# A change to a kernel

A Trainium2 kernel in raw Bass. Each change is traced through the code before it is run; then its result is given, and at the end why.

## The inputs

From the reference program:

~~~python
kernel_name = 'mk_gnn_resnorm_d4_gnn_r8_37c6e9'
~~~

The reference program's inputs, by name, type and shape:

~~~text
x: float32 [6250, 64]
src: int32 [200000]
dst: int32 [200000]
L0_gnn_W: float32 [64, 64]
L0_gnn_b: float32 [64]
L1_gnn_U: float32 [64, 64]
L1_gnn_V: float32 [64, 64]
L2_gnn_W: float32 [64, 128]
L2_gnn_b: float32 [64]
L3_gnn_W1: float32 [128, 64]
L3_gnn_b1: float32 [64]
L3_gnn_W2: float32 [64, 64]
L3_gnn_b2: float32 [64]
L3_gnn_Wg: float32 [64, 64]
L3_gnn_bg: float32 [64]
~~~

## The kernel

This version passes the check below. Parts that the changes do not touch are left out, as marked.

~~~python
from contextlib import ExitStack
import numpy as np
import concourse.bass as bass
from concourse import mybir
from concourse.alu_op_type import AluOpType as ALU
ACT = mybir.ActivationFunctionType
F32 = mybir.dt.float32
BF16 = mybir.dt.bfloat16
I32 = mybir.dt.int32
U16 = mybir.dt.uint16
AX_X = mybir.AxisListType.X
P = 128
NODES = 6250
EDGES = 200000
D = 64
EPS = 1e-5
NT = -(-NODES // P)
NTP = NT + NT % 2
EG = -(-NTP // 8)
FULL = NODES // P
REST = NODES - FULL * P
ID_BITS = 13
LOG = 18
COLS = (1 << LOG) // P
COL_BITS = LOG - 7
ONE_BITS = 0x40000000
KEY_MASK = (1 << (2 * ID_BITS)) - 1
SENTINEL = float(np.uint32(ONE_BITS | KEY_MASK).view(np.float32))
EP = 125
EC = EDGES // EP
assert EP * EC == EDGES and EDGES < 1 << LOG and NODES < 1 << ID_BITS
LEVELS = 3
MCOLS = NT * P
PART = [0, 32, NT]
HEAD = 4
SLOTS = 5
ROUNDS = NTP // SLOTS
assert SLOTS * ROUNDS == NTP and PART[1] == 8 * HEAD
HEAD_AT = [0, 1, 2, 3, 4, 5, ROUNDS]
TAIL_AT = [0, 1, 2, 3, 4, ROUNDS]
MTILES = LEVELS * NTP
ROOT = [0, 32, NTP]
CHUNKS = -(-EDGES // (P * 32)) * 32
ROWS = (1 << LOG) // P
WIN = 448
WPT = MCOLS // WIN
assert WIN * WPT == MCOLS
WINDOWS = NTP * WPT
RINGW = 7
PACK = 4
assert WPT % RINGW == 0
NI = -(-(-(-EDGES // P) + WINDOWS) // 16) * 16
NIB = -(-NI // P)
NIP = NIB * P
WB = -(-WINDOWS // P)
HOTS = 16
FILLS = -(-NIP // 512)
LO = 64
NLO, NHI = LO + 1, MCOLS // LO + 1
TRIO = 3
STEPS = 522
ROW_LEN = STEPS * P
STEP_COLS = 29
PIECES = STEPS // STEP_COLS
assert PIECES * STEP_COLS == STEPS and TRIO * ROW_LEN >= EDGES
TCOLS = TRIO * (NLO + NHI)
SHARES = [280, 22, 26, 23, 26, 27, 26, 32, 28, 32]
G = 4
GROUPS = -(-EDGES // (P * G))
ITEMS = GROUPS + NT - 1
ITEMS += (-ITEMS) % 4
ITEM_BLOCKS = -(-ITEMS // P)
ITEMS_PAD = ITEM_BLOCKS * P
KEY_ROWS = (1 << LOG) // (P * G)
assert ITEMS_PAD <= KEY_ROWS
RING = 8
GLAG = 1
GR = -(-GROUPS // RING) * RING
SPAN = 7 * RING
HALF_SPAN = SPAN // 2
assert GR % SPAN == 0
def group_banks(layer, g):
    if g < HEAD:
        return 0, 2, 1
    return (7, 6, 4 + g % 2) if layer < 2 else (g % 2, 2, 4 + g % 2)
def sort_plan():
    steps, cur = [], 0
    def add(kind, **how):
        nonlocal cur
        steps.append(dict(how, kind=kind, src=cur, dst=1 - cur))
        cur = 1 - cur
    def col(bit):
        return bit - COL_BITS if bit >= COL_BITS else bit
    for k in range(1, COL_BITS):
        for j in range(k - 1, -1, -1):
# ... lines 96 to 99 left out
    for k in range(COL_BITS + 1, LOG + 1):
        add("turn", bit=None)
        for j in range(k - 1, 6, -1):
            add("stage", stride=col(j), direction=col(k) if k < LOG else None, unflip=(j == k - 1))
        add("turn", bit=k if k < LOG else None)
        for j in range(6, -1, -1):
            add("stage", stride=j, direction=None, unflip=False)
    return steps
def build_gnn(nc, x_in, src_in, dst_in, w0, b0, u1, v1, w2l, b2l, w1, b1, w2, b2, wg, bg, out):
# ... lines 109 to 112 left out
    adj = nc.dram_tensor("adjacency", [MTILES * P, MCOLS], BF16).ap()
    b_table = nc.dram_tensor("b_table", [NTP * P, D], F32).ap()
    src_rows = nc.dram_tensor("src_rows", [ITEMS_PAD, G * P], BF16).ap()
    dst_rows = nc.dram_tensor("dst_rows", [2, TRIO * ROW_LEN], BF16).ap()
    key_rows = nc.dram_tensor("key_rows", [KEY_ROWS, G * P], F32).ap()
    with ExitStack() as ctx:
        def sb(name, shape, dt):
            return ctx.enter_context(nc.sbuf_tensor(name, shape, dt))
        def sem(name):
            return ctx.enter_context(nc.semaphore(name))
# ... lines 123 to 159 left out
        def part(n):
            return region[:, n * COLS:(n + 1) * COLS]
# ... lines 162 to 169 left out
        def item_part(n):
            return region[:, 4 * COLS + n * NIP:4 * COLS + (n + 1) * NIP]
# ... lines 172 to 199 left out
        X = sb("X", [P, NTP, D], F32)
        AGG = sb("AGG", [P, NTP, D], F32)
# ... lines 202 to 236 left out
        spare = x3[:].rearrange("p a b -> p (a b)")[:, NTP * 3 * D:]
        at = 0
        def ring(count, size, dt):
            nonlocal at
            n = count * size * (2 if dt == F32 else 1)
            v = spare[:, at:at + n]
            at += n
            return (v.bitcast(F32) if dt == F32 else v).rearrange("p (s n) -> p s n", s=count)
        BGT = ring(RING, G * D, F32).rearrange("p s (j f) -> p s j f", j=G)
        BT = ring(4, G * D, F32)
        AT = ring(4, 3 * D, BF16)
        SROW = ring(4, G * P, BF16)
        OT = ring(2, G * P, BF16)
        OS = ring(4, G * P, F32).rearrange("p s (j n) -> p s j n", j=G)
        SG = ring(2, G * D, F32).rearrange("p s (j f) -> p s j f", j=G)
        MG = ring(2, G * (D + 1), F32).rearrange("p s (j f) -> p s j f", j=G)
        H = ring(2, G * P, F32)
        gidx = sb("gidx", [P, SPAN * G], I32)
        ps = ctx.enter_context(nc.psum_tensor("ps", [P, 8, 512], F32))
# ... lines 256 to 278 left out
        pair_product = sem("pair_product")
        pairT_copied = sem("pairT_copied")
        centred = sem("centred")
        total_zeroed = sem("total_zeroed")
        x2_ready = sem("x2_ready")
        weights_copied = sem("weights_copied")
        gate_weights = sem("gate_weights")
        gidx_ready = sem("gidx_ready")
        item_col = sem("item_col")
        keys_stored = sem("keys_stored")
        items_gathered = sem("items_gathered")
        items_turned = sem("items_turned")
        sorted_step = sem("sorted_step")
        half_sorted = sem("half_sorted")
        turned = sem("turned")
        turn_out = sem("turn_out")
        stored = [sem("stored0"), sem("stored1")]
        adj_done = sem("adj_done")
        tri_made = sem("tri_made")
        tri_in = sem("tri_in")
        parts_copied = sem("parts_copied")
        parts_out = sem("parts_out")
        piece_in = [sem(f"piece_in{n}") for n in range(3)]
        args_ready = sem("args_ready")
        signs_done = sem("signs_done")
        grid_added = sem("grid_added")
        grid_diff = sem("grid_diff")
        s_turned = sem("s_turned")
        s_copied = sem("s_copied")
        below_made = sem("below_made")
        below_used = sem("below_used")
        past_made = sem("past_made")
        past_used = sem("past_used")
        slots_turned = sem("slots_turned")
        tabs_in = sem("tabs_in")
        pairs_in = sem("pairs_in")
        pair_cleared = sem("pair_cleared")
        cols_turned = sem("cols_turned")
        cols_copied = sem("cols_copied")
        item_done = sem("item_done")
        evicted = sem("evicted")
        strip_out = sem("strip_out")
        heavy_hot = sem("heavy_hot")
        heavy_step = sem("heavy_step")
        heavy_split = sem("heavy_split")
        heavy_out = [sem("heavy_out0"), sem("heavy_out1")]
        hot_ready = sem("hot_ready")
        item_copied = sem("item_copied")
        rows_landed = [sem(f"rows_landed{n}") for n in range(SLOTS)]
        rows_free = sem("rows_free")
        tiles_split = sem("tiles_split")
        agg_ready = sem("agg_ready")
        table_out = sem("table_out")
        srows_out = sem("srows_out")
        srow_landed = [sem(f"srow_landed{n}") for n in range(4)]
        b_landed = [sem(f"b_landed{n}") for n in range(RING)]
        groups_landed = sem("groups_landed")
        group_uses = sem("group_uses")
        at_ready = sem("at_ready")
        b_copied = sem("b_copied")
        ot_ready = sem("ot_ready")
        os_ready = sem("os_ready")
        h_ps_ready = sem("h_ps_ready")
        rows_ready = sem("rows_ready")
        b_added = sem("b_added")
        turn_passed = sem("turn_passed")
        h_ready = sem("h_ready")
        g_ps_ready = sem("g_ps_ready")
        gate_ready = sem("gate_ready")
        gated_ready = sem("gated_ready")
        sum_ready = sem("sum_ready")
        sum_taken = sem("sum_taken")
        stored_out = sem("stored_out")
        mark = {}
        class Seq:
            def __init__(self, eng, s):
                self.eng, self.s, self.n = eng, s, 0
            def done(self, ins):
                self.n += 1
                ins.then_inc(self.s, 1)
                return self.n
            def link(self, ins):
                self.done(ins)
                self.eng.wait_ge(self.s, self.n)
            def mark(self, name, ins):
                mark[name] = self.done(ins)
        heavy_src, heavy_dst = hot_dst[:, 0, 0:P], hot_dst[:, 1, :]
        def bank_of(e, i):
            word = e.alloc_register("word")
            e.load(word, pack_tab[0:1, bass.ds(i >> 2, 1)])
            e.reg_alu(word, word, e.snap((i & 3) * 3), op=ALU.logical_shift_right)
            return e.snap(e.snap(word) & 7)
        block = ctx.enter_context(nc.Block())
        def repeat(col, n):
            return col.to_broadcast([col.shape[0], n])
        def over_f(v):
            return v.unsqueeze(2).to_broadcast([P, v.shape[1], D])
        @block.vector
        def _(e):
            q = Seq(e, dve)
            q.done(e.memset(wb[:], 0.0))
            q.done(e.memset(bg_sb[:], 0.0))
            q.done(e.memset(tri[:], 0.0))
            q.done(e.memset(ones[:], 1.0))
            q.done(e.memset(ones_b[:], 1.0))
            q.done(e.memset(zero_col[:], 0.0))
            q.done(e.memset(X[:, FULL:NTP, :], 0.0))
            q.done(e.memset(keys[1][:, EC:COLS], SENTINEL))
            q.mark("cleared", e.memset(keys[0], SENTINEL))
            e.wait_ge(consts, 18)
            for b in range(7):
                ins = e.tensor_scalar(part_i[:, b:b + 1], part_i[:, b:b + 1], b, 1,
                                      ALU.logical_shift_right, ALU.bitwise_and)
            q.link(ins)
            q.link(e.tensor_copy(sign[:], part_i[:, 0:7]))
            q.link(e.tensor_scalar(sign[:], sign[:], -2.0, 1.0, ALU.mult, ALU.add))
            q.done(e.tensor_copy(iota_f[:], iota_i[:]))
            q.done(e.tensor_copy(iota_b[:], iota_i[:]))
            q.done(e.tensor_copy(part_f[:], part_i[:, 7:8]))
            q.done(e.tensor_copy(ident_b[:], ident[:]))
            q.done(e.tensor_copy(win_f[:], win_p[:]))
            q.done(e.tensor_copy(tri_h, tri_f))
            q.done(e.tensor_scalar(tri_r, tri_i, -0.5, None, ALU.add))
            q.mark("tri", e.tensor_copy(step_up[:, LO:2 * LO], step_up[:, 0:LO]))
            q.link(e.memset(sel[:, :, 0], 1.0))
            for n, (group, scaled) in enumerate(((WPT, 9363), (RINGW, 18725))):
                t_f, t_i = item_w[:, 2 * n, 0:WB], item_w[:, 2 * n + 1, 0:WB].bitcast(I32)
                q.link(e.tensor_scalar(t_i, win_f[:], float(scaled), None, ALU.mult))
                q.link(e.tensor_scalar(t_i, t_i, 17, None, ALU.logical_shift_right))
                q.link(e.tensor_copy(t_f, t_i))
                q.done(e.scalar_tensor_tensor(out=sel[:, :, 1 + n], in0=t_f, scalar=float(group), in1=win_f[:],
# ... lines 410 to 436 left out
            for n, s in enumerate(plan):
# ... lines 438 to 442 left out
                if n and not turned_in:
                    e.wait_ge(sorted_step, stages[n])
                halves = 2 if turned_in or turned_next else 1
                for half in range(halves):
                    if turned_in:
# ... lines 448 to 455 left out
                    def view(t, high, down):
                        if ck is None:
                            return t.rearrange("p (a t c) -> p a t c", t=2, c=1 << cj)[:, :, high, :]
                        lo, hi = min(cj, ck), max(cj, ck)
                        w = t.rearrange("p (a t b u c) -> p a t b u c", t=2, u=2, c=1 << lo,
                                        b=1 << (hi - lo - 1))
                        return w[:, :, down, :, high, :] if ck > cj else w[:, :, high, :, down, :]
                    if s["kind"] == "sign":
                        c = s["bit"] - COL_BITS
                        ins = e.tensor_scalar(b, a, sign[:, c:c + 1], None, ALU.mult)
                    else:
                        for down in ((0,) if ck is None else (0, 1)):
                            for high in (0, 1):
                                op = ALU.min if high == down else ALU.max
                                if s["unflip"]:
                                    ins = e.scalar_tensor_tensor(out=view(b, high, down), in0=view(a, 1, down),
                                                                 scalar=-1.0, in1=view(a, 0, down),
                                                                 op0=ALU.mult, op1=op)
                                else:
                                    ins = e.tensor_tensor(view(b, high, down), view(a, 0, down),
                                                          view(a, 1, down), op)
# ... lines 477 to 480 left out
            S = keys[last % 2]
# ... lines 482 to 522 left out
            q.link(e.scalar_tensor_tensor(out=tops, in0=S, scalar=SENTINEL, in1=runs, op0=ALU.is_lt, op1=ALU.mult))
            q.mark("max_run", e.tensor_reduce(small[:, 6:7], tops, AX_X, ALU.max))
            e.wait_ge(slots_turned, 1)
            q.mark("tabs", e.tensor_copy(pack_rows[:], ps[0:NIB, 0, 0:P // PACK]))
# ... lines 527 to 537 left out
            e.wait_ge(longest_row, 1)
            q.link(e.tensor_reduce(srow[0:1, 0, 0:1], ps[0:1, 7, P:2 * P], AX_X, ALU.max))
            many = srow[0:1, 0, 1:2]
            q.link(e.tensor_scalar(many, srow[0:1, 0, 0:1], 128.0, None, ALU.is_gt))
# ... lines 542 to 637 left out
            def split(src, to, t0, t1, rest):
                v, parts = src[:, t0:t1, :], x3[:, to * NTP + t0:to * NTP + t1, :]
                q.link(e.tensor_copy(parts[:, :, 0:D], v))
                q.link(e.tensor_tensor(rest, v, parts[:, :, 0:D], ALU.subtract))
                q.link(e.tensor_copy(parts[:, :, D:2 * D], rest))
                q.link(e.tensor_tensor(rest, rest, parts[:, :, D:2 * D], ALU.subtract))
                q.link(e.tensor_copy(parts[:, :, 2 * D:], rest))
            def group_tiles(g):
                return 8 * g, min(8 * g + 8, NTP)
            def sum_rows(layer, g):
                t0, t1 = group_tiles(g)
                mean = stat[:, 0, t0:t1]
                e.wait_ge(dve, q.n)
                q.link(e.tensor_reduce(mean, X[:, t0:t1, :], AX_X, ALU.add))
                q.mark(f"mean{layer}_{g}", e.tensor_scalar(mean, mean, -1.0 / D, None, ALU.mult))
            def sum_squares(layer, g):
                t0, t1 = group_tiles(g)
                e.wait_ge(centred, 2 * (layer * EG + g) + 2)
                q.done(e.tensor_reduce(stat[:, 1, t0:t1], T1[:, t0:t1, :], AX_X, ALU.add))
            def variance(name, t0, t1):
                e.wait_ge(dve, q.n)
                q.mark(name, e.tensor_scalar(stat[:, 1, t0:t1], stat[:, 1, t0:t1], 1.0 / D, EPS, ALU.mult, ALU.add))
            def inverse_root(n, t0, t1):
                e.wait_ge(root_ready, n)
                q.link(e.reciprocal(stat[:, 0, t0:t1], stat[:, 2, t0:t1]))
            def normalise(t0, t1):
                return q.done(e.tensor_tensor(X[:, t0:t1, :], X[:, t0:t1, :], over_f(stat[:, 0, t0:t1]), ALU.mult))
            def split_group(layer, g):
                t0, t1 = group_tiles(g)
                if layer:
                    if t0 in ROOT:
                        inverse_root(2 * layer - 1 + ROOT.index(t0), t0, ROOT[ROOT.index(t0) + 1])
                    normalise(t0, t1)
                    e.wait_ge(dve, q.n)
                split(X if layer else T1, (layer + 1) % 2, t0, t1, AGG[:, t0:t1, :])
                e.sem_inc(tiles_split, t1 - t0)
            def take_sums(layer, g):
                t0, t1 = 8 * g, min(8 * g + 8, NT)
                if layer == 1:
                    q.done(e.tensor_copy(AGG[:, t0:t1, :], acc_ps[:, t0:t1, :]))
                else:
                    sc = scale[:, 0 if layer == 0 else 1, t0:t1]
                    q.done(e.tensor_tensor(AGG[:, t0:t1, :], acc_ps[:, t0:t1, :], over_f(sc), ALU.mult))
                mark[f"agg{layer}_{g}"] = q.n
            def b_bank(g):
                return 7 if g < 2 else 6 + g % 2
            def b_rows(g):
                t0, t1 = group_tiles(g)
                inverse_root(5 + g, t0, t1)
                e.wait_ge(pair_product, g + 1)
                q.mark(f"p_{g}", e.tensor_tensor(
                    AGG[:, t0:t1, :], ps[:, b_bank(g), 0:(t1 - t0) * D].rearrange("p (t f) -> p t f", f=D),
                    over_f(stat[:, 0, t0:t1]), ALU.mult))
            def finish_group(layer, g):
# ... lines 692 to 701 left out
                elif layer == 1:
                    q.done(e.scalar_tensor_tensor(out=xs, in0=o, scalar=0.0, in1=xs, op0=ALU.max, op1=ALU.add))
                else:
                    q.done(e.tensor_tensor(xs, o, T1[:, t0:t1, :], ALU.add))
                mark[f"out{layer}_{g}"] = q.n
# ... lines 707 to 722 left out
                                                    None, ALU.subtract))
            for layer in range(3):
                if layer == 2:
                    q.link(e.tensor_tensor(T1[:], X[:], bias[:, 1, :].unsqueeze(1).to_broadcast([P, NTP, D]), ALU.add))
                e.wait_ge(agg_ready, 2 * layer + 1)
                for g in range(HEAD):
                    take_sums(layer, g)
                for g in range(HEAD):
                    finish_group(layer, g)
                    if g >= 2:
                        sum_squares(layer, g - 2)
                        if layer == 2:
                            variance(f"var2_{g - 2}", *group_tiles(g - 2))
                    if layer == 2 and g >= 3:
                        b_rows(g - 3)
                if layer < 2:
                    sum_squares(layer, HEAD - 2)
                    sum_squares(layer, HEAD - 1)
                    variance(f"var{layer}_0", 0, ROOT[1])
                    for g in range(HEAD):
                        split_group(layer + 1, g)
                e.wait_ge(agg_ready, 2 * layer + 2)
                q.done(e.memset(AGG[:, NT:NTP, :], 0.0))
                for g in range(HEAD, EG):
                    take_sums(layer, g)
                for g in range(HEAD, EG):
                    finish_group(layer, g)
                    if layer == 2:
                        sum_squares(2, g - 2)
                        variance(f"var2_{g - 2}", *group_tiles(g - 2))
                        b_rows(g - 3)
                if layer < 2:
                    for g in range(HEAD, EG):
                        sum_squares(layer, g)
                    variance(f"var{layer}_1", ROOT[1], NTP)
                    for g in range(HEAD, EG):
                        split_group(layer + 1, g)
            for g in (EG - 2, EG - 1):
                sum_squares(2, g)
                variance(f"var2_{g}", *group_tiles(g))
                b_rows(g - 2)
            b_rows(EG - 2)
            b_rows(EG - 1)
            q.done(e.memset(MG[:, :, :, D:D + 1], 1.0))
            q.done(e.memset(H[D:D + 1, :, :], 1.0))
            for g in range(EG):
                t0, t1 = group_tiles(g)
                e.wait_ge(pair_product, EG + (g + 1 if g < 4 else min(g + 2, EG)))
                q.mark(f"a_{g}", e.tensor_tensor(
                    T1[:, t0:t1, :], ps[:, g % 4, 0:(t1 - t0) * D].rearrange("p (t f) -> p t f", f=D),
                    over_f(stat[:, 0, t0:t1]), ALU.mult))
                e.wait_ge(dve, q.n)
                split(T1, 0, t0, t1, rest_a[:, g % 2, 0:t1 - t0, :])
            mark["a_split"] = q.n
            def make_hot_t(i, rnd, s, first):
                e.wait_ge(srow_landed[s], 16 * rnd + 16)
                if not first:
                    e.wait_ge(rows_ready, i - 1)
                e.tensor_scalar(OT[:, s % 2, :], SROW[:, s, :], part_f[:, 0:1], None,
                                ALU.is_equal).then_inc(ot_ready, 1)
            def add_b(i, s):
                g = e.snap(e.value_load(group_tab[0:1, bass.ds(i, 1)], min_val=0, max_val=GROUPS))
                slot = e.snap(e.value_load(slot_tab[0:1, bass.ds(i, 1)], min_val=0, max_val=RING - 1))
                e.wait_ge(rows_ready, i + 1)
                e.wait_ge(groups_landed, g)
                e.tensor_tensor(BT[:, s, :], ps[:, 6 + s % 2, 0:G * D],
                                BGT[:, bass.ds(slot, 1), :, :].rearrange("p s j f -> p (s j f)"), ALU.add
                                ).then_inc(b_added, 1)
            def make_hot(i, s, first):
                if not first:
                    e.wait_ge(sum_ready, i - 3)
                for j in range(G):
                    ins = e.tensor_scalar(OS[:, s, j, :], iota_f[:], src_items[:, bass.ds(G * i + j, 1)],
                                          None, ALU.is_equal)
                ins.then_inc(os_ready, 1)
            def gated(i, u, first):
                e.wait_ge(gate_ready, i + 1)
                if not first:
                    e.wait_ge(sum_ready, i - 1)
                e.tensor_tensor(MG[:, u, :, 0:D], SG[:, u, :, :],
                                ps[:, 2 + u, :].rearrange("p (j f) -> p j f", j=G)[:, :, 0:D],
                                ALU.mult).then_inc(gated_ready, 1)
            def add_sum(i, u):
                tile_reg = e.snap(e.value_load(tile_tab[0:1, bass.ds(i, 1)], min_val=0, max_val=NTP - 1))
                e.wait_ge(sum_ready, i + 1)
                e.wait_ge(sum_taken, i + 1)
                a = total[:, bass.ds(tile_reg, 1), :].rearrange("p a f -> p (a f)")
                e.tensor_tensor(a, a, ps[:, 4 + u, 0:D + 1], ALU.add).then_inc(sum_taken, 1)
            e.wait_ge(total_zeroed, 1)
            e.sem_inc(sum_taken, 1)
            for i in range(8):
                if i >= 2:
                    add_b(i - 2, (i - 2) % 4)
                make_hot_t(i, i // 4, i % 4, i < 2)
                if i >= 4:
                    gated(i - 4, i % 2, i < 6)
                if i >= 5:
                    add_sum(i - 5, (i - 5) % 2)
                if i >= 1:
                    make_hot(i - 1, (i - 1) % 4, i < 5)
            with e.Fori(2, ITEMS // 4) as r:
                for s in range(4):
                    i = 4 * r + s
                    add_b(i - 2, (s + 2) % 4)
                    make_hot_t(i, r, s, False)
                    gated(i - 4, s % 2, False)
                    add_sum(i - 5, (s + 1) % 2)
                    make_hot(i - 1, (s + 3) % 4, False)
            make_hot(ITEMS - 1, (ITEMS - 1) % 4, False)
            for i in (ITEMS - 2, ITEMS - 1):
                add_b(i, i % 4)
            for i in range(ITEMS - 4, ITEMS):
                gated(i, i % 2, False)
                add_sum(i - 1, (i - 1) % 2)
            add_sum(ITEMS - 1, (ITEMS - 1) % 2)
            e.wait_ge(sum_taken, ITEMS + 1)
            q.link(e.tensor_scalar(stat[:, 0, :], total[:, :, D], 1.0, None, ALU.max))
            q.link(e.reciprocal(scale[:, 2, :], stat[:, 0, :]))
            e.wait_ge(x2_ready, 1)
            for g in range(EG):
                t0, t1 = group_tiles(g)
                q.link(e.tensor_tensor(AGG[:, t0:t1, :], total[:, t0:t1, 0:D], over_f(scale[:, 2, t0:t1]), ALU.mult))
                q.done(e.tensor_tensor(X[:, t0:t1, :], X[:, t0:t1, :], AGG[:, t0:t1, :], ALU.add))
                sum_rows(3, g)
                if g >= 2:
                    sum_squares(3, g - 2)
                if g == EG - 2:
                    variance("var3_0", 0, ROOT[1])
            sum_squares(3, EG - 2)
            inverse_root(5 + EG, 0, ROOT[1])
            mark["first_rows"] = normalise(0, ROOT[1])
# ... lines 854 to 858 left out
        def _(e):
            def const(ins):
                ins.then_inc(consts, 1)
# ... lines 862 to 913 left out
            def centre(layer, g):
                n = layer * EG + g
                t0, t1 = 8 * g, min(8 * g + 8, NTP)
                xs = X[:, t0:t1, :]
                e.wait_ge(dve, mark[f"mean{layer}_{g}"])
                e.tensor_tensor(xs, xs, over_f(stat[:, 0, t0:t1]), ALU.add).then_inc(centred, 1)
                e.wait_ge(centred, 2 * n + 1)
                e.tensor_tensor(T1[:, t0:t1, :], xs, xs, ALU.mult).then_inc(centred, 1)
# ... lines 922 to 925 left out
            def keep_ids(g, half):
                n = HALF_SPAN * G
                e.tensor_copy(gidx[:, half * n:(half + 1) * n], dst_pad[:, bass.ds(G * g, n)]).then_inc(gidx_ready, 1)
            def gather_group(span, u, first):
# ... lines 930 to 936 left out
                if not first:
                    used = e.snap(e.value_load(last_use[0:1, bass.ds(g - RING, 1)], min_val=1, max_val=ITEMS))
                    e.wait_ge(b_added, used)
                if u % HALF_SPAN == 0:
                    e.wait_ge(gidx_ready, 2 * span + u // HALF_SPAN + 1)
# ... lines 942 to 952 left out
            for u in range(SPAN):
                gather_group(0, u, True)
            with e.Fori(1, GR // SPAN) as span:
                for u in range(SPAN):
# ... lines 957 to 963 left out
        def _(e):
# ... lines 965 to 1018 left out
            with e.Fori(0, heavy) as i:
                bank = bank_of(e, i)
                step = e.snap(bank - e.snap(last_bank))
                at = e.snap(e.snap(window) + ((step * step + 255) >> 8), min_val=1, max_val=WINDOWS)
                e.reg_mov(window, at)
                e.reg_mov(last_bank, bank)
                tile = e.snap(((at - 1) * 9363) >> 17, min_val=0, max_val=NTP - 1)
                col = e.snap((at - 1 - tile * WPT) * WIN, min_val=0, max_val=MCOLS - WIN)
                for n in range(2):
                    e.wait_ge(heavy_split, i * 2 + (n + 1))
# ... lines 1029 to 1034 left out
            def load_tiles(part, use, lev, r):
                lo, hi = PART[part] * P, PART[part + 1] * P
                for n in range(SLOTS):
                    e.wait_ge(rows_free, use * SLOTS + (n + 1))
                    e.dma_start(tile_rows[n][:, 0:hi - lo], adj[bass.ds((lev * NTP + r * SLOTS + n) * P, P), lo:hi]
                                ).then_inc(rows_landed[n], 16)
            def load_rounds(layer, part, cuts):
                for r0, r1 in zip(cuts, cuts[1:]):
                    before = e.snap(levels * ((2 * layer + part) * ROUNDS + r0))
                    with e.Fori(0, levels) as lev:
                        with e.Fori(r0, r1) as r:
                            load_tiles(part, before + lev * (r1 - r0) + r - r0, lev, r)
            for layer in range(3):
                load_rounds(layer, 0, TAIL_AT if layer else [0, ROUNDS])
                if layer == 0:
                    e.wait_ge(dve, mark["item_rows"])
# ... lines 1051 to 1058 left out
            def load_ids(i, s, first):
                if not first:
                    e.wait_ge(ot_ready, i - 3)
                e.dma_start(SROW[:, s, :], src_rows[bass.ds(i, 1), :].to_broadcast([P, G * P])
                            ).then_inc(srow_landed[s], 16)
            for s in range(4):
                load_ids(s, s, True)
            with e.Fori(1, ITEMS // 4) as rnd:
                for s in range(4):
# ... lines 1068 to 1075 left out
        def _(e):
# ... lines 1077 to 1085 left out
            def take_signs(t):
                e.wait_ge(args_ready, t + 1)
                if t >= 3:
                    e.wait_ge(grid_added, t - 2)
                e.activation(signs[:, t % 3, :], ps[:, 4 + t % 3, 0:TCOLS], ACT.Sign).then_inc(signs_done, 1)
            for k, n in enumerate(turns):
# ... lines 1092 to 1094 left out
                if k == 0:
                    e.wait_ge(dve, mark["consts_dve"])
                c = None if s["bit"] is None else s["bit"] - COL_BITS
                for bank in range(4):
                    e.wait_ge(turned, 4 * k + bank + 1)
                    r = slice(bank * 512, bank * 512 + 512)
                    e.activation(keys[s["dst"]][:, r], turn_ps[:, r], ACT.Copy,
                                 scale=1.0 if c is None else sign[:, c:c + 1]).then_inc(turn_out, 1)
            e.wait_ge(sorted_step, stages[last])
            e.dma_start(key_rows.rearrange("(p a) e -> p (a e)", p=P), keys[last % 2]).then_inc(keys_stored, 16)
# ... lines 1105 to 1119 left out
            def clear(bank):
                e.activation(ps[:, bank, 0:WIN], repeat(zero_col[:], WIN), ACT.Copy).then_inc(evicted, 1)
# ... lines 1122 to 1127 left out
            with e.Fori(0, NTP // 2) as r:
                for h in range(2):
                    e.load(ends, need_tab[0:1, bass.ds(r * WPT + h * (WPT // 2), WPT // 2)])
                    e.wait_ge(stored[h], r * 16 + 16)
                    for v in range(WPT):
                        if v % 2 == 0:
                            both = e.snap(ends[v // 2])
                        e.wait_ge(item_done, ((both >> 12 if v % 2 else both) & 4095) + 2 * HOTS)
                        e.activation(stage[:, h, v * WIN:(v + 1) * WIN], ps[:, v % RINGW, 0:WIN], ACT.Copy
                                     ).then_inc(strip_out, 1)
                        for u in ([v - 1] if v else []) + ([v] if v == WPT - 1 else []):
                            e.wait_ge(strip_out, r * (2 * WPT) + (h * WPT + u + 1))
                            clear(u % RINGW)
            def turn_items(b):
                e.wait_ge(items_turned, b + 1)
                e.activation(src_items[:, b * G * P:(b + 1) * G * P].rearrange("p (i j) -> p j i", j=G),
                             ps[:, 7, :].rearrange("p (j i) -> p j i", j=G), ACT.Copy).then_inc(item_copied, 1)
            def zero_banks(b0, b1):
                e.activation(psf[:, b0 * 512:b1 * 512], repeat(zero_col[:], (b1 - b0) * 512), ACT.Copy
                             ).then_inc(acc_zeroed, 1)
            def pair_copy(g):
                w = (min(8 * g + 8, NTP) - 8 * g) * D
                e.wait_ge(pair_turned, g + 1)
                e.activation(pairT[:, g, 0:w], ps[:, 3, 0:w], ACT.Copy).then_inc(pairT_copied, 1)
            def root(name, t0, t1):
                e.wait_ge(dve, mark[name])
                e.activation(stat[:, 2, t0:t1], stat[:, 1, t0:t1], ACT.Sqrt).then_inc(root_ready, 1)
            def copy_group(layer, g):
                n, w = layer * EG + g, (min(8 * g + 8, NTP) - 8 * g) * D
                e.wait_ge(agg_turned, n + 1)
                if n >= 2:
                    e.wait_ge(product, n - 1)
                agg_bank, x_bank, _ = group_banks(layer, g)
                e.activation(aggT[:, g % 2, 0:w], ps[:, agg_bank, 0:w], ACT.Copy).then_inc(aggT_copied, 1)
                if layer:
                    e.wait_ge(x_turned, n - EG + 1)
                    e.activation(xT[:, g % 2, 0:w], ps[:, x_bank, 0:w], ACT.Copy).then_inc(xT_copied, 1)
# ... lines 1165 to 1167 left out
            for layer in range(3):
                for b in range(layer, ITEM_BLOCKS if layer == 2 else layer + 1):
                    turn_items(b)
                for g in range(EG):
# ... lines 1172 to 1197 left out
            def copy_part(i, u, first):
                t = e.snap(e.value_load(tile_tab[0:1, bass.ds(i, 1)], min_val=0, max_val=NTP - 1))
                if not first:
                    e.wait_ge(rows_ready, i - 3)
                e.activation(AT[:, u, :], x3[:, bass.ds(t, 1), :].rearrange("p a f -> p (a f)"), ACT.Copy
                             ).then_inc(at_ready, 1)
            def hidden(i, u, first):
                e.wait_ge(h_ps_ready, i + 1)
                if not first:
                    e.wait_ge(g_ps_ready, i - 1)
                pair = H[0:D, u, :].rearrange("p (a h n) -> p a h n", h=2, n=P)
                for h in range(2):
                    ins = e.activation(pair[:, :, h, :],
                                       ps[h * D:(h + 1) * D, u, 0:2 * P].rearrange("p (a n) -> p a n", n=P),
                                       ACT.Relu, bias=b1col[h * D:(h + 1) * D, 0:1])
                ins.then_inc(h_ready, 1)
            def gate(i, u, first):
                e.wait_ge(g_ps_ready, i + 1)
                if not first:
                    e.wait_ge(gated_ready, i - 1)
                e.activation(SG[:, u, :, :], ps[:, 2 + u, :].rearrange("p (j f) -> p j f", j=G)[:, :, D:2 * D],
                             ACT.Sigmoid).then_inc(gate_ready, 1)
            e.wait_ge(dve, mark["a_split"])
            copy_part(0, 0, True)
            copy_part(1, 1, True)
            for i in range(8):
                if i >= 1:
# ... lines 1225 to 1240 left out
        def _(e):
# ... lines 1242 to 1248 left out
            e.wait_ge(weights_copied, 2)
            e.matmul(ps[0:D + 1, 6, D:2 * D], w2t[:, :], wg_sb[:], start=True, stop=True).then_inc(gate_weights, 1)
            e.wait_ge(tri_in, 48)
            e.wait_ge(dve, mark["w2cat"])
            def grid_add(t):
                e.wait_ge(signs_done, t + 1)
                span = NLO + NHI
                for k in range(TRIO):
                    ins = e.matmul(ps[0:NLO, 7, 0:NHI], signs[:, t % 3, k * span:k * span + NLO],
                                   signs[:, t % 3, k * span + NLO:(k + 1) * span], start=(t == 0 and k == 0),
                                   stop=(t == STEPS - 1 and k == TRIO - 1), skip_group_check=True)
                ins.then_inc(grid_added, 1)
            def grid_args(t):
                piece, c = t // STEP_COLS, t % STEP_COLS
                if c == 0:
                    e.wait_ge(piece_in[piece % 3], 32 * (piece // 3 + 1))
                if t >= 3:
                    e.wait_ge(signs_done, t - 2)
                e.matmul(ps[:, 4 + t % 3, 0:TCOLS], edge_rows3[:, piece % 3, c * P:(c + 1) * P], tri[:],
                         start=True, stop=True).then_inc(args_ready, 1)
            for k, n in enumerate(turns):
                for t in range(sum(SHARES[0:k]), sum(SHARES[0:k + 1])):
# ... lines 1271 to 1290 left out
            for m in range(16):
# ... lines 1292 to 1295 left out
                for k in range(WB):
                    n = min(P, WINDOWS - k * P)
                    ins = e.matmul(ps[0:n, 4, k:k + 1], below[:, m, k * P:k * P + n], ones_b[:],
                                   start=(m == 0 and k == 0), stop=(m == 15), skip_group_check=True)
                if m % G == G - 1:
                    ins = e.matmul(ps[0:1, 4, 64:64 + NT], ones_b[:],
                                   below[:, m, WPT:WINDOWS].rearrange("p (t v) -> p t v", v=WPT)[:, :, 0],
                                   start=False, stop=(m == 15), skip_group_check=True)
            ins.then_inc(below_used, 1)
            for k in range(WB):
                n = min(P, WINDOWS - k * P)
                e.wait_ge(past_made, k + 1)
                for b in range(NIB):
                    ins = e.matmul(ps[:, 4, 128 + 3 * b:131 + 3 * b], past[0:n, k % 2, b * P:(b + 1) * P],
                                   sel[0:n, k, :], start=(k == 0 and b == 0), stop=(k == WB - 1),
                                   skip_group_check=True)
                ins.then_inc(past_used, 1)
            e.wait_ge(dve, mark["slots"])
            e.wait_ge(s_copied, 1)
            e.matmul(ps[0:NIB, 0, 0:P // PACK], item_w[:, 4, :], pack_w[:, 0, :], start=True, stop=False)
            e.matmul(ps[0:NIB, 0, 0:P // PACK], item_w[:, 0, :], pack_w[:, 1, :], start=False, stop=True
                     ).then_inc(slots_turned, 1)
            e.wait_ge(dve, mark["grid"])
            e.matmul(ps[:, 7, 0:NHI], step_up[:], grid[0:NLO, 0, :], start=True, stop=True).then_inc(grid_diff, 1)
            e.wait_ge(dve, mark["max_run"])
            e.transpose(ps[0:1, 7, P:2 * P], small[:, 6:7], ident[:]).then_inc(longest_row, 1)
            e.wait_ge(dve, mark["last_items"])
            e.matmul(ps[0:NT, 4, 110:111], srow[0:1, 4, 0:NT], ones[0:1, 0:1], start=True, stop=True
                     ).then_inc(last_item_col, 1)
            e.wait_ge(dve, mark["item_cmp"])
            e.matmul(ps[0:1, 6, 0:ITEMS], ones[0:NT, 0:1], item_cmp[:, 0:ITEMS], start=True, stop=True
                     ).then_inc(item_tiles, 1)
            e.matmul(ps[0:1, 5, 0:GR], ones[0:NT - 1, 0:1], group_cmp, start=True, stop=True).then_inc(group_uses, 1)
            for b in range(ITEM_BLOCKS):
                ins = e.matmul(ps[:, 4, 112 + b:113 + b], item_cmp[:, b * P:(b + 1) * P], ones[0:NT, 0:1],
                               start=True, stop=True)
            ins.then_inc(item_col, 1)
            e.wait_ge(pairs_in, 16 * NIB)
# ... lines 1334 to 1348 left out
            with e.Fori(0, NI // HOTS // 2) as r:
                e.load(packed, pack_tab[0:1, bass.ds(r * (2 * HOTS // PACK), 2 * HOTS // PACK)])
                for k in range(2 * HOTS):
# ... lines 1352 to 1357 left out
                    e.matmul(psf[:, bass.ds(at_bank, WIN)], hot_src[:, k // HOTS, :, k % HOTS], hot_dst[:, k % HOTS, :],
                             start=False, stop=False, skip_group_check=True).then_inc(item_done, 1)
            with e.Fori(0, heavy) as i:
                e.wait_ge(heavy_hot, i + 1)
                e.matmul(ps[:, 7, 0:WIN], heavy_src, heavy_dst, start=True, stop=True).then_inc(item_done, 1)
            def turn_items(b):
                if b:
                    e.wait_ge(item_copied, b)
                for j in range(G):
                    c = (b * G + j) * P
                    ins = e.matmul(ps[:, 7, j * P:(j + 1) * P], item_rows[:, c:c + P], ident_b[:],
                                   start=True, stop=True)
                ins.then_inc(items_turned, 1)
            levels = e.snap(e.value_load(ctl[0:1, 0:1], min_val=1, max_val=LEVELS))
            weights = [(wb[:, 0, :], None), (wt[:, 1, :], wt[:, 0, :]), (wt[:, 2, :], wt[:, 3, :])]
            def add_tiles(layer, part, use, r):
                for n in range(SLOTS):
                    e.wait_ge(rows_landed[n], use * 16 + 16)
                    for t in range(PART[part], PART[part + 1]):
                        c = (t - PART[part]) * P
                        for k in range(3):
                            ins = e.matmul(acc_ps[:, t, :], tile_rows[n][:, c:c + P],
                                           x3[:, bass.ds(r * SLOTS + ((layer + 1) % 2 * NTP + n), 1),
                                              k * D:(k + 1) * D].rearrange("p a f -> p (a f)"),
                                           start=False, stop=False, skip_group_check=True)
                    ins.then_inc(rows_free, 1)
            def add_rounds(layer, part, cuts):
                for m, (r0, r1) in enumerate(zip(cuts, cuts[1:])):
                    before = e.snap(levels * ((2 * layer + part) * ROUNDS + r0))
                    with e.Fori(0, levels) as lev:
                        with e.Fori(r0, r1) as r:
                            if part == 0:
                                e.wait_ge(tiles_split, r * SLOTS + (layer * NTP + SLOTS))
                            add_tiles(layer, part, before + lev * (r1 - r0) + r - r0, r)
                    yield m
                e.wait_ge(rows_free, levels * ((2 * layer + part + 1) * NTP) + SLOTS)
                e.sem_inc(agg_ready, 1)
            for layer in range(3):
                e.wait_ge(acc_zeroed, 2 * layer + 1)
                for m in add_rounds(layer, 0, TAIL_AT if layer else [0, ROUNDS]):
                    if layer:
                        tail(layer - 1, m)
                def turn_group(layer, g):
                    n, t0, t1 = layer * EG + g, 8 * g, min(8 * g + 8, NTP)
                    bank, x_bank, _ = group_banks(layer, g)
                    e.wait_ge(dve, mark[f"agg{layer}_{HEAD - 1 if g < HEAD else EG - 1}"])
                    if g:
                        e.wait_ge(aggT_copied, n)
# ... lines 1406 to 1420 left out
                def group_product(layer, g):
# ... lines 1422 to 1431 left out
                    for k in range((min(8 * g + 8, NTP) - 8 * g) // 2):
                        o = ps[:, bank, k * P:(k + 1) * P]
                        ins = e.matmul(o, aggT[:, g % 2, k * P:(k + 1) * P], wa, start=True, stop=not layer)
                        if layer:
                            ins = e.matmul(o, xT[:, g % 2, k * P:(k + 1) * P], wx, start=False, stop=True)
                    ins.then_inc(product, 1)
                def pair_range(g):
                    return enumerate(range(8 * g, min(8 * g + 8, NTP), 2))
                def turn_pairs(g):
                    e.wait_ge(centred, 2 * (2 * EG + g) + 1)
                    if g:
                        e.wait_ge(pairT_copied, g)
                    for k, t in pair_range(g):
                        ins = e.transpose(ps[:, 3, k * P:(k + 1) * P],
                                          X[:, t:t + 2, :].rearrange("p a f -> p (a f)"), ident[:])
                    ins.then_inc(pair_turned, 1)
                def pair_products(g, bank, w):
                    for k, t in pair_range(g):
                        ins = e.matmul(ps[:, bank, k * P:(k + 1) * P], pairT[:, g, k * P:(k + 1) * P], wb[:, 5 + w, :],
                                       start=True, stop=True)
                    ins.then_inc(pair_product, 1)
                def b_products(g):
                    e.wait_ge(pairT_copied, g + 1)
                    if g >= 2:
                        e.wait_ge(dve, mark[f"p_{g - 2}"])
                        e.wait_ge(dve, mark[f"agg2_{EG - 1}"])
                    elif g:
                        e.wait_ge(dve, mark["p_0"])
                    else:
                        e.wait_ge(item_copied, ITEM_BLOCKS)
                    pair_products(g, 7 if g < 2 else 6 + g % 2, 1)
                e.wait_ge(dve, mark["item_rows"])
                for b in range(layer, ITEM_BLOCKS if layer == 2 else layer + 1):
                    turn_items(b)
                e.wait_ge(acc_zeroed, 2 * layer + 2)
                for m in add_rounds(layer, 1, HEAD_AT):
                    if m < HEAD:
                        turn_group(layer, m)
                    if 1 <= m <= HEAD:
                        group_product(layer, m - 1)
                    if layer == 2 and 2 <= m <= HEAD:
                        turn_pairs(m - 2)
                    if layer == 2 and m == 3:
                        b_products(0)
                def tail(layer, m):
                    if m < EG - HEAD:
                        turn_group(layer, HEAD + m)
                    if 1 <= m <= EG - HEAD:
                        group_product(layer, HEAD + m - 1)
            turn_group(2, HEAD)
            b_products(1)
            for g in range(HEAD, EG):
                if g < EG - 1:
                    turn_group(2, g + 1)
                group_product(2, g)
                turn_pairs(g - 1)
                b_products(g - 2)
            turn_pairs(EG - 1)
            b_products(EG - 2)
            b_products(EG - 1)
            for g in range(EG):
                if g >= 4:
                    e.wait_ge(dve, mark[f"a_{g - 4}"])
                elif g < 2:
                    e.wait_ge(xT_copied, 2 * EG)
                pair_products(g, g % 4, 0)
            def edge_rows(i, s, first):
                e.wait_ge(at_ready, i + 1)
                e.wait_ge(ot_ready, i + 1)
                if not first:
                    e.wait_ge(b_added, i - 1)
                for j in range(G):
                    for k in range(3):
                        ins = e.matmul(ps[:, 6 + s % 2, j * D:(j + 1) * D], OT[:, s % 2, j * P:(j + 1) * P],
                                       AT[:, s, k * D:(k + 1) * D], start=(k == 0), stop=(k == 2))
                ins.then_inc(rows_ready, 1)
            def turn_rows(i, s, first):
                e.wait_ge(b_added, i + 1)
                if not first:
                    e.wait_ge(h_ready, i - 1)
                e.sem_inc(turn_passed, 1)
                for j in range(G // 2):
                    ins = e.transpose(ps[:, s % 2, j * P:(j + 1) * P], BT[:, s, j * P:(j + 1) * P], ident[:])
                ins.then_inc(h_ps_ready, 1)
            def interact(i, u, first):
                e.wait_ge(h_ready, i + 1)
                if not first:
                    e.wait_ge(gated_ready, i - 1)
                for j in range(G):
                    ins = e.matmul(ps[:, 2 + u, j * P:(j + 1) * P], H[0:D + 1, u, j * P:(j + 1) * P], w2cat[:],
                                   start=True, stop=True)
                ins.then_inc(g_ps_ready, 1)
            def sum_edges(i, s, first):
                u = s % 2
                e.wait_ge(gated_ready, i + 1)
                e.wait_ge(os_ready, i + 1)
                if not first:
                    e.wait_ge(sum_taken, i)
                for j in range(G):
                    ins = e.matmul(ps[:, 4 + u, 0:D + 1], OS[:, s, j, :], MG[:, u, j, :], start=(j == 0),
                                   stop=(j == G - 1))
                ins.then_inc(sum_ready, 1)
            e.wait_ge(dve, mark["a_split"])
            for i in range(8):
                edge_rows(i, i % 4, i < 2)
                if i >= 1:
                    turn_rows(i - 1, (i - 1) % 4, i < 3)
                if i >= 2:
                    interact(i - 2, i % 2, i < 4)
                if i >= 3:
                    sum_edges(i - 3, (i - 3) % 4, i < 5)
            with e.Fori(2, ITEMS // 4) as rnd:
                for s in range(4):
                    i = 4 * rnd + s
                    edge_rows(i, s, False)
                    turn_rows(i - 1, (s + 3) % 4, False)
                    interact(i - 2, s % 2, False)
                    sum_edges(i - 3, (s + 1) % 4, False)
            turn_rows(ITEMS - 1, (ITEMS - 1) % 4, False)
            for i in (ITEMS - 2, ITEMS - 1):
                interact(i, i % 2, False)
                sum_edges(i - 1, (i - 1) % 4, False)
            sum_edges(ITEMS - 1, (ITEMS - 1) % 4, False)
_INS = ["x", "src", "dst", "L0_gnn_W", "L0_gnn_b", "L1_gnn_U", "L1_gnn_V", "L2_gnn_W", "L2_gnn_b",
        "L3_gnn_W1", "L3_gnn_b1", "L3_gnn_W2", "L3_gnn_b2", "L3_gnn_Wg", "L3_gnn_bg"]
def kernel(**inputs):
    import numpy as _np
    import concourse.bacc as _bacc
    from concourse import mybir as _mybir
    from concourse.bass_utils import run_bass_kernel_spmd as _run
    nc = _bacc.Bacc("TRN2", target_bir_lowering=False, num_devices=1)
    arrays, args = {}, []
    for name in _INS:
        a = _np.ascontiguousarray(inputs[name])
        arrays[f"in_{name}_dram"] = a
        args.append(nc.dram_tensor(f"in_{name}_dram", a.shape, _mybir.dt.from_np(a.dtype), kind="ExternalInput").ap())
    args.append(nc.dram_tensor("out_0_dram", (NODES, D), _mybir.dt.float32, kind="ExternalOutput").ap())
    build_gnn(nc, *args)
    r = _run(nc, [arrays], core_ids=[0])
    return r.results[0]["out_0_dram"]
~~~

## The check

Each version is built for the chip and then run in the instruction-level simulator with its race detector on. The run must end, and the outputs must be finite and agree with the reference within bounds. A version can fail by a data race, a semaphore race, a deadlock, NaN or inf, wrong values, a read of memory that it has not written, or a refusal by the build. The simulator fills memory that was never written with NaN and refuses most reads of bytes that still belong to an earlier tile.

## Change 1, to the kernel above

~~~diff
--- before.py
+++ after.py
@@ -341,6 +341,7 @@
         h_ps_ready = sem("h_ps_ready")
         rows_ready = sem("rows_ready")
         b_added = sem("b_added")
+        parts_summed = sem("parts_summed")
         turn_passed = sem("turn_passed")
         h_ready = sem("h_ready")
         g_ps_ready = sem("g_ps_ready")
@@ -785,7 +786,13 @@
                 slot = e.snap(e.value_load(slot_tab[0:1, bass.ds(i, 1)], min_val=0, max_val=RING - 1))
                 e.wait_ge(rows_ready, i + 1)
                 e.wait_ge(groups_landed, g)
-                e.tensor_tensor(BT[:, s, :], ps[:, 6 + s % 2, 0:G * D],
+                for h in range(2):
+                    three = ps[:, 6 + h, 0:6 * D].rearrange("p (j k f) -> p j f k", j=2, k=3)
+                    ins = e.tensor_reduce(BT[:, s, h * P:(h + 1) * P].rearrange("p (j f) -> p j f", j=2), three, AX_X,
+                                          ALU.add)
+                ins.then_inc(parts_summed, 1)
+                e.wait_ge(parts_summed, i + 1)
+                e.tensor_tensor(BT[:, s, :], BT[:, s, :],
                                 BGT[:, bass.ds(slot, 1), :, :].rearrange("p s j f -> p (s j f)"), ALU.add
                                 ).then_inc(b_added, 1)
             def make_hot(i, s, first):
@@ -1499,11 +1506,11 @@
                 e.wait_ge(at_ready, i + 1)
                 e.wait_ge(ot_ready, i + 1)
                 if not first:
-                    e.wait_ge(b_added, i - 1)
+                    e.wait_ge(parts_summed, i)
                 for j in range(G):
-                    for k in range(3):
-                        ins = e.matmul(ps[:, 6 + s % 2, j * D:(j + 1) * D], OT[:, s % 2, j * P:(j + 1) * P],
-                                       AT[:, s, k * D:(k + 1) * D], start=(k == 0), stop=(k == 2))
+                    at = j % 2 * 3 * D
+                    ins = e.matmul(ps[:, 6 + j // 2, at:at + 3 * D], OT[:, s % 2, j * P:(j + 1) * P],
+                                   AT[:, s, :], start=True, stop=True, skip_group_check=True)
                 ins.then_inc(rows_ready, 1)
             def turn_rows(i, s, first):
                 e.wait_ge(b_added, i + 1)
@@ -1533,7 +1540,7 @@
                 ins.then_inc(sum_ready, 1)
             e.wait_ge(dve, mark["a_split"])
             for i in range(8):
-                edge_rows(i, i % 4, i < 2)
+                edge_rows(i, i % 4, i < 1)
                 if i >= 1:
                     turn_rows(i - 1, (i - 1) % 4, i < 3)
                 if i >= 2:
~~~

### Trace

1. The diff, hunk by hunk.
   - A semaphore `parts_summed` is added.
   - `add_b` (VectorE) now runs two `tensor_reduce` from PSUM banks 6 and 7, columns 0:384, into the halves of `BT[:, s, :]`. The second increments `parts_summed`, which VectorE then waits on. The add is in place on `BT` with `BGT` and increments `b_added`.
   - `edge_rows` (TensorE) issues 4 matmuls of 192 columns into banks 6 and 7 in place of 12 of 64 columns into bank `6 + s % 2`. Its reuse wait changes from `b_added >= i - 1` to `parts_summed >= i`.
   - In the warm-up loop, `edge_rows` takes `i < 1` as first instead of `i < 2`.

2. Shapes in `edge_rows`. `at = j % 2 * 3 * D` gives 0, 192, 0, 192, and `6 + j // 2` gives 6, 6, 7, 7. The outputs cover columns 0:384 of 512 in each bank, so each matmul stays inside one 2 KiB bank. The stationary operand is `OT` [128,128] bf16 and the moving operand is `AT[:, s, :]` [128,192] bf16, the full row that `copy_part` writes from `x3` (3*D wide). Both operands are legal. `at` is a local name in `edge_rows`; the `at` of `ring` is in another scope and is not touched.

3. Written bits. Does the second `start=True` in bank 6 (columns 192:384) harm columns 0:192? The Trainium skill's PSUM page says that a first matmul clears bits over the bank, not data, and overwrites its own columns. Nothing accumulates now, as every matmul has `start=True, stop=True`, so cleared bits have no later reader. All 384 columns are written before `rows_ready` rises.

4. The reduce view. `"p (j k f) -> p j f k"` with j=2, k=3 gives f=64 from 384 columns. Element (j,f,k) is column 192j+64k+f, and block k holds the k-th bf16 part. The reduction over the innermost k yields [128,2,64], matching `BT[:, s, h*P:(h+1)*P]` viewed as j=2, f=64. Half h, local j is edge column 2h+j, and the matmul put j=2h+j' in bank 6+h at 192j'. For j=3: bank 7, column 192, `BT` columns 192:256, the same place as the old `j * D`. The sum is of three fp32 values into fp32 `BT`, so no precision is lost beyond rounding. VectorE reads one PSUM tensor per reduce and writes SBUF; the add has both inputs in SBUF starting at partition 0. Values agree with the old ones.

5. Read after write on VectorE. Do the reduces land before the in-place add reads `BT`? The VectorE page warns that program order alone does not protect this. The second reduce carries `ins.then_inc(parts_summed, 1)` and the line `e.wait_ge(parts_summed, i + 1)` follows. The first reduce has no increment, but VectorE is a strict FIFO, so the second's completion covers it. At item 0 the value goes 0 to 1 and the wait is 1; at item 9 it is 10. Only VectorE increments it, once per item, so no other increment can satisfy either waiter.

6. Banks 6 and 7 reused for every item. Can `edge_rows(i)` write while item i-1 is being read? Item 0 has no new wait, but follows `e.wait_ge(dve, mark["a_split"])`, after VectorE's `b_rows` reads of banks 6 and 7. Item 1 is not first and waits for 1, that is both reduces of item 0. Item 2 waits for 2. Item 8, in the loop, waits for 8, so item 7 has been reduced. The last waits for ITEMS-1. In the other direction each reduce follows `rows_ready >= i + 1`, raised by the fourth matmul, and matmuls complete in program order. The add no longer reads PSUM, so releasing at `parts_summed` rather than `b_added` is enough. In this phase the printed ScalarE functions `hidden` and `gate` read banks 0 to 3, and `sum_edges` uses 4 and 5: no collision.

7. `BT` slot reuse. The reduces overwrite slot i%4, last read by the transposes of `turn_rows(i-4)`. For i=4, `turn_rows(0)` is issued on TensorE in trip 1, before `edge_rows(4)`, whose `rows_ready` of 5 gates the reduces. Ordered.

8. `OT`, `AT` and `BGT` reuse. `make_hot_t(i)` waits for `rows_ready >= i - 1`, covering `edge_rows(i-2)` on the two-slot `OT`. `copy_part(i)` waits for `rows_ready >= i - 3`, covering `edge_rows(i-4)`. `BGT` is still last read by the instruction that increments `b_added`, which `gather_group` waits on through `used`; the rest of that function is left out.

9. Tighter pipeline: is there a cycle? `edge_rows(i)` now needs `add_b(i-1)`, which VectorE issues in trip i+1, so trip i has to finish first.
   - Trip i holds `add_b(i-2)` (rows_ready i-1), `make_hot_t(i)` (rows_ready i-1), `gated(i-4)`, `add_sum(i-5)` and `make_hot(i-1)`.
   - For i=8: `gated(4)` needs `gate(4)`, hence `interact(4)`, issued by TensorE in trip 6. `add_sum(3)` needs `sum_edges(3)`, trip 6. `make_hot(7)` needs sum_ready 4, also `sum_edges(3)`. Then `add_b(7)` in trip 9 needs rows_ready 8, from `edge_rows(7)` in trip 7.
   - TensorE trip 7 itself waits for b_added 7 (`add_b(6)`, VectorE trip 8) and gated_ready 5 (`gated(4)`, VectorE trip 8). Neither depends on `edge_rows(8)`.
   
   The printed part closes without a cycle.

10. The ends of the pipeline. For i=1, VectorE trips 0 and 1 hold only unguarded or row-landed work, then trip 2 runs `add_b(0)` and frees `edge_rows(1)`. For i=4, `add_b(3)` is in trip 5, behind `gated(0)`, whose `interact(0)` is in TensorE trip 2. At the tail, `edge_rows(ITEMS-1)` needs `add_b(ITEMS-2)`, behind `make_hot(ITEMS-1)`, which waits for sum_ready ITEMS-4 from `sum_edges(ITEMS-5)` in TensorE trip ITEMS-2. That is before the blocked instruction.

11. ScalarE order. Could `gate(i-4)` sit behind `hidden(i-1)`, which would need `turn_rows(i-1)` after `edge_rows(i)`? The loop body is left out (lines 1225 to 1240) and is not guessed at. The printed start, `copy_part(0)`, `copy_part(1)` and then a body beginning at `i >= 1`, shows no such lag, and gate lags of two or three trips would both be free.

12. Removed wait. TensorE no longer waits on `b_added` in `edge_rows`; `turn_rows` keeps `e.wait_ge(b_added, i + 1)`, which guards the transposes' reads. `turn_passed` is unchanged. No SBUF is added, and one semaphore is added; the total cannot be formed from the printed lines.

13. Weighing. No fault is found in values, ordering or counts. The riskiest new access is TensorE writing both banks 6 and 7 for each item while VectorE has just read them; `e.wait_ge(parts_summed, i)` together with `i < 1` closes it. What remains is the unseen ScalarE order and the builder's acceptance of the four-dimensional reduce view. The forecast is a pass.

Verdict before the run: it passes the check (chance of passing: 88 in 100).

### Result

The version passed the check. It also gave the right result on a Trainium2 chip.

## Why change 1 passed

A near version failed with a data race:

~~~text
PsumBankConflict: PSUM bank conflict (core 0): DVE READ(ps) and the earlier PE WRITE(ps) both use PSUM bank 4, partitions 0-31, and nothing orders them: the earlier instruction is PE instruction #27323 and engine DVE is only synchronized with PE instructions through #27319.
Prior Instruction I-28036 :  PE Matmult out=[dt.float32@ps_set+2368:[[4096, 128], [1, 192]]] in=[dt.bfloat16@x3_set+15744:[[28800, 128], [1, 192]], dt.bfloat16@x3_set+18944:[[28800, 128], [1, 128]]] start_tensor_calc=True stop_tensor_calc=True tile_size=(128, 128) tile_position=(0, 0)  update:S[rows_ready]++1
[cut]
~~~

From that version to this one:

~~~diff
--- before.py
+++ after.py
@@ -787,6 +787,6 @@
                 e.wait_ge(rows_ready, i + 1)
                 e.wait_ge(groups_landed, g)
-                for h, at in ((0, 0), (1, P)):
-                    three = ps[:, 6 - 2 * h + s % 2, at:at + 6 * D].rearrange("p (j k f) -> p j f k", j=2, k=3)
+                for h in range(2):
+                    three = ps[:, 6 + h, 0:6 * D].rearrange("p (j k f) -> p j f k", j=2, k=3)
                     ins = e.tensor_reduce(BT[:, s, h * P:(h + 1) * P].rearrange("p (j f) -> p j f", j=2), three, AX_X,
                                           ALU.add)
@@ -1507,8 +1507,8 @@
                 e.wait_ge(ot_ready, i + 1)
                 if not first:
-                    e.wait_ge(b_added, i - 1)
+                    e.wait_ge(parts_summed, i)
                 for j in range(G):
-                    at = (j % 2) * 3 * D + (P if j >= 2 else 0)
-                    ins = e.matmul(ps[:, (6 if j < 2 else 4) + s % 2, at:at + 3 * D], OT[:, s % 2, j * P:(j + 1) * P],
+                    at = j % 2 * 3 * D
+                    ins = e.matmul(ps[:, 6 + j // 2, at:at + 3 * D], OT[:, s % 2, j * P:(j + 1) * P],
                                    AT[:, s, :], start=True, stop=True, skip_group_check=True)
                 ins.then_inc(rows_ready, 1)
@@ -1541,5 +1541,5 @@
             e.wait_ge(dve, mark["a_split"])
             for i in range(8):
-                edge_rows(i, i % 4, i < 2)
+                edge_rows(i, i % 4, i < 1)
                 if i >= 1:
                     turn_rows(i - 1, (i - 1) % 4, i < 3)
~~~

The easiest break is a PSUM bank shared by two uses. Each item's 768 columns need two banks. This version puts them in `ps[:, 6 + j // 2, at:at + 3 * D]`, and in this phase only `add_b` reads banks 6 and 7. One buffer per bank then suffices, because `e.wait_ge(parts_summed, i)` with `i < 1` holds item i's matmuls until both reduces of item i-1 are done.

The near version kept two buffers by using bank `4 + s % 2` for j >= 2, which `sum_edges` and `add_sum` also use. The message's write at element 2368 is 4*512 + 320: bank 4, columns 320:512, so j = 3 of an even item, and it updates `rows_ready`. The DVE read is cut off. It is likely `add_sum`: `add_sum(0)` in trip 5 follows `rows_ready` 4, while `edge_rows(4)`, which raises it to 5, needs only `b_added` 3. Different columns do not help. The skill's PSUM page gives the deciding rule, and the message applies it: two engines on one bank and quadrant must be ordered, whatever the address. The page says the chip raises an error there; the near version on a chip is not run.

The trace in hindsight. The forecast was right. Step 6 decided it: it counts the new wait at items 0, 1, 2, 8 and the last, and notes that `sum_edges` uses banks 4 and 5, exactly where the near version collided. Steps 9 and 10 recount correctly, for example `add_b(7)` in trip 9 needing `rows_ready` 8. Step 11 rests on left-out ScalarE lines and says so, yet adds "gate lags of two or three trips would both be free", which is a guess, since the place of `gate` relative to `hidden` is unprinted. Step 8 leaves part of `gather_group` open. The pass settles that the ScalarE order does not hang and that the build accepts the reduce view.

To carry over. When a change widens a PSUM output into another bank, list every reader and writer of that bank in the same phase and check their order by bank, not by column. When it cuts two buffers to one, check that the reuse wait follows the last read of the item just before.
